# A change to a kernel

A Trainium2 kernel in raw Bass. Each change is traced through the code before it is run; then its result is given, and at the end why.

## The inputs

From the reference program:

~~~python
kernel_name = 'mk_gnn_preln_d4_gnn_r32_34ef06'
~~~

The reference program's inputs, by name, type and shape:

~~~text
x: float32 [3125, 256]
src: int32 [53125]
dst: int32 [53125]
edge_attr_4: float32 [53125, 4]
edge_attr_64: float32 [53125, 64]
L0_gnn_gamma: float32 [256]
L0_gnn_beta: float32 [256]
L0_gnn_W1: float32 [256, 256]
L0_gnn_a_src1: float32 [4, 64]
L0_gnn_a_dst1: float32 [4, 64]
L0_gnn_b1: float32 [256]
L0_gnn_W2: float32 [256, 256]
L0_gnn_a_src2: float32 [8, 32]
L0_gnn_a_dst2: float32 [8, 32]
L0_gnn_b2: float32 [256]
L0_gnn_Wu: float32 [512, 256]
L0_gnn_bu: float32 [256]
L1_gnn_mlp_w: float32 [5, 512, 256]
L1_gnn_mlp_b: float32 [5, 256]
L1_gnn_ew1: float32 [5, 1, 128]
L1_gnn_ew2: float32 [5, 3, 128]
L1_gnn_bn_g: float32 [5, 256]
L1_gnn_bn_b: float32 [5, 256]
L2_gnn_W: float32 [256, 256]
L2_gnn_b: float32 [256]
L3_gnn_W1: float32 [256, 576]
L3_gnn_b1: float32 [256]
L3_gnn_W2: float32 [256, 256]
L3_gnn_b2: float32 [256]
L3_gnn_W_ih: float32 [768, 256]
L3_gnn_b_ih: float32 [768]
L3_gnn_W_hh: float32 [768, 256]
L3_gnn_b_hh: float32 [768]
~~~

## The kernel

This version passes the check below. Parts that the changes do not touch are left out, as marked.

~~~python
from contextlib import ExitStack
import numpy as np
import concourse.bass as bass
from concourse import mybir
F32 = mybir.dt.float32
F16 = mybir.dt.float16
BF16 = mybir.dt.bfloat16
I32 = mybir.dt.int32
U32 = mybir.dt.uint32
ALU = mybir.AluOpType
ACT = mybir.ActivationFunctionType
AX = mybir.AxisListType
ET = mybir.EngineType
P = 128
# ... lines 15 to 21 left out
U = 4
GR = 128
NB = 4
S = GR * NB
# ... lines 26 to 75 left out
        self.engine, self.semaphore, self.base, self.n = engine, semaphore, 0, 0
# ... lines 77 to 102 left out
    _, values = nc.values_load_multi_w_load_instructions(
        table[0:1, bass.ds(at, count)], engines=[engine], min_val=0, max_val=top,
        skip_runtime_bounds_check_because="the table is clamped to this range when it is made")
    return values
def program(nc, a, out):
    top = ExitStack()
    with top:
        def sb(name, shape, dt, ctx=top):
            return ctx.enter_context(nc.sbuf_tensor(name, shape, dt))
        def ps(name, shape, dt, ctx):
            return ctx.enter_context(nc.psum_tensor(name, shape, dt))
# ... lines 114 to 134 left out
        iota_bf = sb("iota_bf", [P, P], BF16)
        ident_bf = sb("ident_bf", [P, P], BF16)
# ... lines 137 to 188 left out
        with ExitStack() as ctx:
# ... lines 190 to 198 left out
            hist = ps("hist", [P, NT], F32, ctx)
# ... lines 200 to 203 left out
            with nc.Block() as block:
# ... lines 205 to 225 left out
                def _(dve):
# ... lines 227 to 230 left out
                    o.did(nc.vector.tensor_copy(iota_bf[:], iota_i[:]))
# ... lines 232 to 235 left out
                    o.did(nc.vector.tensor_scalar(ident_bf[:], iota_row[:], pidx[:, 0:1], None, ALU.is_equal))
# ... lines 237 to 242 left out
                    with dve.Fori(0, HJ // HB) as b:
                        with_slot = bass.ds(b % 2, 1)
                        dve.wait_ge(hots_used, b + 1)
                        nc.vector.tensor_tensor(
                            lo_hot[:, with_slot].rearrange("p o j n -> p (o j) n"),
                            iota_bf[0:HP].unsqueeze(1).broadcast_to([HP, HB, P]),
                            lo_f[:, bass.ds(b * HB, HB)].unsqueeze(2).broadcast_to([HP, HB, P]), ALU.is_equal)
                        nc.vector.tensor_tensor(
                            hi_hot[:, with_slot].rearrange("p o j n -> p (o j) n"),
                            iota_bf[0:HP, 0:NT].unsqueeze(1).broadcast_to([HP, HB, NT]),
# ... lines 253 to 331 left out
        with ExitStack() as ctx:
# ... lines 333 to 370 left out
            sums = ps("c_sums", [P, 512], F32, ctx)
            first_all = ps("c_first_all", [P, 512], F32, ctx)
# ... lines 373 to 377 left out
            few = ps("few", [P, 512], F32, ctx)
            turned = [ps(f"turned{i}", [P, 512], F32, ctx) for i in range(4)]
# ... lines 380 to 599 left out
        with ExitStack() as ctx:
# ... lines 601 to 608 left out
            p_zT = [ps(f"p_zT{i}", [P, 2, P], F32, ctx) for i in range(2)]
            p_h = [ps(f"p_h{i}", [P, HD], F32, ctx) for i in range(2)]
            p_s = [ps(f"p_s{i}", [P, 2 * HW], F32, ctx) for i in range(2)]
            p_b = ps("p_b", [1, 1024], F32, ctx)
# ... lines 613 to 735 left out
        with ExitStack() as ctx:
# ... lines 737 to 739 left out
            with ExitStack() as inner:
# ... lines 741 to 752 left out
                hotT = sb("hotT", [P, U, P], F32, inner)
# ... lines 754 to 762 left out
                p_in = ps("p_in", [U * HW, P], F32, inner)
                p_run = ps("p_run", [P, U, HW], F32, inner)
                p_top = ps("p_top", [P, U, HW + 1], F32, inner)
                p_tab = ps("p_tab", [P, U, 2 * HW], F32, inner)
                p_out = [ps(f"p_out{q}", [P, 2, 512], F32, inner) for q in range(2)]
# ... lines 768 to 779 left out
                with nc.Block() as block:
# ... lines 781 to 800 left out
                    def _(act):
                        def indices(g, r):
                            nc.scalar.copy(idx[r][:], src_step[:, bass.ds(g * U, U)]).then_inc(idx_ready, 1)
                        def take_scores(g, r, i):
# ... lines 805 to 807 left out
                            nc.scalar.copy(scores[:].rearrange("p (u h) -> p u h", u=U), slots(r)).then_inc(scores_ready, 1)
# ... lines 809 to 818 left out
                        def node_hot(g, q, n):
# ... lines 820 to 824 left out
                            nc.scalar.activation(hotT[:], apart[:], ACT.Relu, bias=1.0, scale=-1.0).then_inc(hotT_ready, 1)
# ... lines 826 to 902 left out
                    def _(pe):
# ... lines 904 to 923 left out
                        def look_up(g, tile):
# ... lines 925 to 928 left out
                            for u in range(U):
                                m = nc.tensor.matmul(p_tab[:, u, :], hotT[:, u, :],
# ... lines 931 to 1135 left out
            with ExitStack() as inner:
# ... lines 1137 to 1140 left out
                p_val = [ps(f"p_val{v}", [P, 4, P], F32, inner) for v in range(2)]
                p_uni = [ps(f"p_uni{v}", [P, D], F32, inner) for v in range(2)]
# ... lines 1143 to 1147 left out
                p_fold = [ps(f"p_fold{v}", [P, 2 * D], F32, inner) for v in range(3)]
# ... lines 1149 to 1151 left out
                p_feat = ps("p_feat", [4 * NT, P], F32, inner)
# ... lines 1153 to 1156 left out
                with nc.Block() as block:
# ... lines 1158 to 1209 left out
                    def _(act):
                        act.wait_ge(feat_turned, 1)
                        nc.scalar.copy(feat[:, 0, :], p_feat[:]).then_inc(feat_high, 1)
                        act.wait_ge(feat_low, 1)
                        nc.scalar.mul(feat[:, 1, :], feat_rest[:], LO).then_inc(feat_ready, 1)
                        for t in range(NT + 2):
# ... lines 1216 to 1218 left out
                            if t >= 2:
# ... lines 1220 to 1222 left out
                                nc.scalar.copy(valT[:, (t - 2) % 5], p_val[t % 2][:]).then_inc(valT_ready, 1)
                        act.wait_ge(fold_ready, 1)
                        for m in range(2):
                            nc.scalar.copy(folded[:, m, 0:2 * D], p_fold[m][:])
                        nc.scalar.copy(folded[:, :, 2 * D:], p_fold[2][:].rearrange("p (m d) -> p m d", m=2)).then_inc(fold_taken, 1)
                        act.wait_ge(fold_ready, 2)
                        nc.scalar.copy(folded_bias[:, 0:2 * D], p_val[0][0:1].rearrange("p k d -> p (k d)"))
                        nc.scalar.copy(folded_bias[:, 2 * D:], p_val[1][0:1, 0:2].rearrange("p k d -> p (k d)")).then_inc(fold_taken, 1)
# ... lines 1231 to 1268 left out
        with ExitStack() as ctx:
# ... lines 1270 to 1276 left out
            p_hi = [ps(f"p_hi{m}", [P, W], F32, ctx) for m in range(2)]
            p_lo = [ps(f"p_lo{m}", [P, W], F32, ctx) for m in range(2)]
            p_new = [ps(f"p_new{m}", [P, W], F32, ctx) for m in range(2)]
            p_turn = [ps(f"l_p_turn{v}", [P, 2, P], F32, ctx) for v in range(2)]
# ... lines 1281 to 1380 left out
            with nc.Block() as block:
# ... lines 1382 to 1449 left out
                def _(act):
# ... lines 1451 to 1464 left out
                    with act.Fori(0, LAYERS) as l:
                        act.wait_ge(scales_ready, l + 1)
                        norm_piece(0)
                        for t in range(NT + 1):
                            if t % PT == 0 and t // PT + 2 == NT // PT:
                                edge_weights = ewT[:, bass.ds(l, 1)].rearrange("p o k c -> p (o k) c")
                                nc.scalar.copy(hT[:, :, FEAT:FEAT + 4], edge_weights)
# ... lines 1472 to 1551 left out
        with ExitStack() as ctx:
# ... lines 1553 to 1565 left out
            p_turn = [ps(f"g_p_turn{v}", [P, 2, P], F32, ctx) for v in range(2)]
            p_prod = [ps(f"g_p_prod{v}", [P, D], F32, ctx) for v in range(2)]
            p_conv = [ps(f"g_p_conv{v}", [P, 2, D], F32, ctx) for v in range(2)]
# ... lines 1569 to 1580 left out
            with nc.Block() as block:
# ... lines 1582 to 1610 left out
                def _(act):
                    apply_tiles(x_sb, hx, applied)
                    for t in range(NT + 1):
                        if t < NT:
                            act.wait_ge(hw_ready, t + 1)
                            nc.scalar.copy(hw_parts[:, t, 0, :], hx[:, t, :]).then_inc(high_ready, 1)
# ... lines 1617 to 1710 left out
        with ExitStack() as ctx:
# ... lines 1712 to 1718 left out
            with ExitStack() as inner:
                row_parts = sb("row_parts", [P, NT, 3, D], BF16, inner)
                attr_w = sb("attr_w", [P, D], F32, inner)
                with ExitStack() as inmost:
# ... lines 1723 to 1726 left out
                    p_turn = [ps(f"m_p_turn{v}", [P, 2, P], F32, inmost) for v in range(2)]
                    p_parts = [[ps(f"m_p_parts{v}{n}", [P, D], F32, inmost) for n in range(2)] for v in range(2)]
                    applied, turned, taken, products, row_ready, col_ready, col_out, w_zero, high_ready, rest_ready, mid_ready = (
                        sem("m_" + x) for x in ("applied", "turned", "taken", "products", "row_ready", "col_ready", "col_out", "w_zero",
                                                "high_ready", "rest_ready", "mid_ready"))
                    with nc.Block() as block:
                        @block.sync
                        def _(sp):
                            sp.dma_start(node_w[:], a["m_W1T"][0:2 * D].rearrange("(k p) d -> p k d", p=P)).then_inc(m_in, 16)
                            sp.dma_start(m_brow[:], a["m_b1"].partition_broadcast(P)).then_inc(m_in, 16)
                            for half in range(2):
                                sp.dma_start(attr_w[half * ED:(half + 1) * ED, :], a["m_W1T"][2 * D:]).then_inc(m_in, 16)
                            for part in range(5):
                                sp.wait_ge(col_ready, (part + 1) * 5)
                                sp.dma_start(col_dram.rearrange("(t p) d -> p t d", p=P)[:, part * 5:part * 5 + 5, :],
                                             col_part[:, part * 5:part * 5 + 5, :]).then_inc(col_out, 16)
                            sp.wait_ge(col_out, 80)
                            sp.wait_ge(w_zero, 1)
                        @block.gpsimd
                        def _(pool):
                            nc.gpsimd.memset(agg_sum[:], 0.0).then_inc(w_zero, 1)
                        @block.tensor
                        def _(pe):
                            def turn(t):
                                if t >= 2:
                                    pe.wait_ge(taken, t - 1)
                                pe.wait_ge(applied, t + 1)
                                for m in range(2):
                                    k = nc.tensor.transpose(p_turn[t % 2][:, m, :], h3[:, t, m * P:(m + 1) * P], ident[:])
                                k.then_inc(turned, 1)
                            turn(0)
                            pe.wait_ge(m_in, 64)
                            for t in range(NT):
                                if t + 1 < NT:
                                    turn(t + 1)
                                pe.wait_ge(taken, t + 1)
                                if t >= 2:
                                    pe.wait_ge(row_ready, t - 1)
                                    pe.wait_ge(col_ready, t - 1)
                                for n in range(2):
                                    for k in range(2):
                                        r = nc.tensor.matmul(p_parts[t % 2][n][:], h3T[:, k, t * P:(t + 1) * P], node_w[:, 2 * n + k, :],
                                                             start=(k == 0), stop=(k == 1))
                                r.then_inc(products, 1)
                        @block.scalar
                        def _(act):
                            apply_tiles(x_sb, h3, applied)
                            for t in range(NT + 1):
                                if t < NT:
                                    act.wait_ge(products, t + 1)
                                    nc.scalar.copy(col_part[:, t, :], p_parts[t % 2][1][:]).then_inc(col_ready, 1)
                                    act.wait_ge(row_ready, t + 1)
                                    nc.scalar.copy(row_parts[:, t, 0, :], row_f[:, t % 4, :]).then_inc(high_ready, 1)
                                if t >= 1:
                                    act.wait_ge(rest_ready, t)
                                    nc.scalar.copy(row_parts[:, t - 1, 1, :], row_f[:, (t - 1) % 4, :]).then_inc(mid_ready, 1)
                        @block.vector
                        def _(dve):
                            def take(t):
                                dve.wait_ge(turned, t + 1)
                                nc.vector.tensor_copy(h3T[:, :, t * P:(t + 1) * P], p_turn[t % 2][:]).then_inc(taken, 1)
                            take(0)
                            dve.wait_ge(m_in, 64)
                            for t in range(NT + 2):
                                if t + 1 < NT:
                                    take(t + 1)
                                if t < NT:
                                    dve.wait_ge(products, t + 1)
                                    nc.vector.tensor_tensor(row_f[:, t % 4, :], p_parts[t % 2][0][:], m_brow[:], ALU.add).then_inc(row_ready, 1)
                                if 1 <= t <= NT:
                                    dve.wait_ge(high_ready, t)
                                    own = row_f[:, (t - 1) % 4, :]
                                    nc.vector.tensor_tensor(own, own, row_parts[:, t - 1, 0, :], ALU.subtract).then_inc(rest_ready, 1)
                                if t >= 2:
                                    dve.wait_ge(mid_ready, t - 1)
                                    nc.vector.tensor_tensor(row_parts[:, t - 2, 2, :], row_f[:, (t - 2) % 4, :], row_parts[:, t - 2, 1, :], ALU.subtract)
                group_rows = [sb(f"m_group_rows{q}", [P, U, REC], I32, inner) for q in range(4)]
                attrs = [sb(f"m_attrs{q}", [P, U, ED], F32, inner) for q in range(2)]
                ends = [rows[:, :, ED:ED + ENDS] for rows in group_rows]
                idx = [sb(f"m_idx{q}", [P, 4], I32, inner) for q in range(2)]
                col_rows = [sb(f"col_rows{q}", [P, 4, D], F32, inner) for q in range(2)]
                msg = [sb(f"m_msg{q}", [P, 4, D], F32, inner) for q in range(2)]
                turn_hot = [sb(f"turn_hot{q}", [P, 4, P], BF16, inner) for q in range(2)]
                sum_hot = [sb(f"sum_hot{q}", [P, 4, P], F32, inner) for q in range(2)]
                hotT = [sb(f"m_hotT{q}", [P, 4, P], BF16, inner) for q in range(2)]
# ... lines 1812 to 1818 stand in the diff
                 added, local_ready) = (sem("e_" + x) for x in (
                     "idx_ready", "turn_hot_ready", "sum_hot_ready", "hotT_ps", "attrT_ps", "turned_sb", "pre_done", "pre_added", "msg_ready",
                     "sums_ready", "added", "local_ready"))
                rows_in = [sem(f"e_rows_in{q}") for q in range(2)]
                group_in = [sem(f"e_group_in{q}") for q in range(4)]
                attrs_ready = sem("e_attrs_ready")
                def two_pairs(engine, pair_of):
                    def both(j):
                        pair_of(j * 2, 2, j)
                        pair_of(j * 2 + 1, 0, j + 1)
                    looped(engine, (GL // 2 - 1) // 2, both)
                with nc.Block() as block:
                    @block.sync
                    def _(sp):
                        def load(g, slot):
                            sp.dma_start(group_rows[slot][:], rec_dram[bass.ds(g * (U * P), U * P), :].rearrange("(p u) c -> p u c", u=U)
                                         ).then_inc(group_in[slot], 16)
                        def load_over(g, slot):
                            sp.wait_ge(idx_ready, g - 1)
                            sp.wait_ge(local_ready, g - 1)
                            sp.wait_ge(attrs_ready, g - 1)
                            sp.nop().then_inc(waits_passed, 1)
                            load(g, slot)
                        for g in range(4):
                            load(g, g)
                        with sp.Fori(1, GL // 4) as j:
                            for slot in range(4):
                                load_over(j * 4 + slot, slot)
                        for g in range(GL // 4 * 4, GL):
                            load_over(g, g % 4)
                    @block.gpsimd
                    def _(pool):
                        def gather(g, q):
                            pool.wait_ge(idx_ready, g + 3)
                            pool.wait_ge(pre_added, g + 1)
                            pool.nop().then_inc(waits_passed, 1)
                            for u in range(4):
                                nc.gpsimd.indirect_dma_start(
                                    col_rows[q][:, u, :], None, col_dram,
                                    bass.IndirectOffsetOnAxis(ap=idx[q][:, u:u + 1].bitcast(U32), axis=0)).then_inc(rows_in[q], 16)
                        def pair_of(i):
                            gather(i * 2, 0)
                            gather(i * 2 + 1, 1)
                        looped(pool, GL // 2, pair_of)
# ... lines 1863 to 1868 stand in the diff
                            for v in range(2):
                                r = nc.tensor.transpose(p_attrT[:, v, :], attrs[q][:, 2 * v:2 * v + 2, :].rearrange("p u c -> p (u c)"), ident[:])
                            r.then_inc(attrT_ps, 1)
                            pe.wait_ge(turn_hot_ready, g + 1)
                            for u in range(4):
                                r = nc.tensor.transpose(p_hotT[:, u, :], turn_hot[q][:, u, :], ident_bf[:])
                            r.then_inc(hotT_ps, 1)
                        def products(g, q, i, tiles):
                            pe.wait_ge(turned_sb, g + 1)
                            pe.wait_ge(pre_added, g + 1)
                            for v in range(2):
                                for half in range(2):
                                    own = slice(half * ED, (half + 1) * ED)
                                    nc.tensor.matmul(p_pre[q][:, half, v, :], attrT[q][own, v, :], attr_w[own, :],
                                                     start=(v == 0), stop=False, skip_group_check=True)
                            for u in range(4):
                                for n in range(3):
                                    r = nc.tensor.matmul(p_pre[q][:, u % 2, u // 2, :], hotT[q][:, u, :],
                                                         row_parts[:, bass.ds(tiles[u], 1), n, :].rearrange("p o d -> p (o d)"),
                                                         start=False, stop=(u >= 2 and n == 2), skip_group_check=True)
                            r.then_inc(pre_done, 1)
                        def add_up(g, q):
                            pe.wait_ge(msg_ready, g + 1)
                            pe.wait_ge(sum_hot_ready, g + 1)
                            for v in range(2):
                                pe.wait_ge(added, g * 4 + 2 * v + 2)
                                for u in range(2):
                                    r = nc.tensor.matmul(p_sum[v][:, u, :], sum_hot[q][:, 2 * v + u, :], msg[q][:, 2 * v + u, :], start=True, stop=True)
                                r.then_inc(sums_ready, 1)
# ... lines 1898 to 1908 stand in the diff
                        two_pairs(pe, pair_of)
                        products(GL - 1, 1, GL // 2 - 1, read_registers(nc, by_src_table, SL - 4, 4, ET.PE, NT - 1))
                        add_up(GL - 2, 0)
                        add_up(GL - 1, 1)
                    @block.scalar
                    def _(act):
                        act.nop().then_inc(idx_ready, 2)
                        act.nop().then_inc(attrs_ready, 2)
                        def pack(g, q, slot, n):
                            act.wait_ge(group_in[slot], n * 16 + 16)
                            if not (isinstance(g, int) and g < 2):
                                act.wait_ge(attrT_ps, g + 1)
                            nc.scalar.copy(attrs[q][:], group_rows[slot][:, :, 0:ED].bitcast(F32)).then_inc(attrs_ready, 1)
                        def prepare(g, q, i, slot, n):
                            act.wait_ge(group_in[slot], n * 16 + 16)
                            if i is not None:
                                act.wait_ge(rows_in[q], i * 64)
                            nc.scalar.copy(idx[q][:], ends[slot][:, :, 0:1].rearrange("p u o -> p (u o)")).then_inc(idx_ready, 1)
                            act.wait_ge(attrT_ps, g + 3)
                            if i is not None:
                                act.wait_ge(pre_done, g - 1)
                            nc.scalar.copy(attrT[q][:], p_attrT[:])
                            act.wait_ge(hotT_ps, g + 1)
                            nc.scalar.copy(hotT[q][:], p_hotT[:]).then_inc(turned_sb, 1)
                        def finish(g, q):
                            act.wait_ge(pre_added, g + 3)
                            nc.scalar.activation(msg[q][:], msg[q][:], ACT.Relu).then_inc(msg_ready, 1)
                        def widen_hot(g, q):
                            act.wait_ge(turn_hot_ready, g + 1)
                            if not (isinstance(g, int) and g < 2):
                                act.wait_ge(sums_ready, g * 2 - 2)
                            nc.scalar.copy(sum_hot[q][:], turn_hot[q][:]).then_inc(sum_hot_ready, 1)
                        def pair_of(i, slot, n):
                            finish(i * 2, 0)
                            pack(i * 2 + 2, 0, slot, n)
                            widen_hot(i * 2 + 1, 1)
                            prepare(i * 2 + 2, 0, i + 1, slot, n)
                            finish(i * 2 + 1, 1)
                            pack(i * 2 + 3, 1, slot + 1, n)
                            widen_hot(i * 2 + 2, 0)
                            prepare(i * 2 + 3, 1, i + 1, slot + 1, n)
                        pack(0, 0, 0, 0)
                        pack(1, 1, 1, 0)
                        prepare(0, 0, None, 0, 0)
                        widen_hot(0, 0)
                        prepare(1, 1, None, 1, 0)
                        two_pairs(act, pair_of)
                        finish(GL - 2, 0)
                        widen_hot(GL - 1, 1)
                        finish(GL - 1, 1)
                    @block.vector
                    def _(dve):
                        TT, TS = nc.vector.tensor_tensor, nc.vector.tensor_scalar
                        dve.nop().then_inc(pre_added, 2)
                        dve.nop().then_inc(added, 4)
                        dve.nop().then_inc(local_ready, 2)
                        def choose(g, q, i, slot, n):
                            dve.wait_ge(group_in[slot], n * 16 + 16)
                            if i is not None:
                                dve.wait_ge(sum_hot_ready, g - 1)
                            TT(local[q][:], ends[slot][:, :, 1:2].rearrange("p u o -> p (u o)"), by_src_first[:, bass.ds(g * 4, 4)], ALU.subtract).then_inc(local_ready, 1)
                            dve.wait_ge(local_ready, g + 3)
                            if i is not None:
                                dve.wait_ge(hotT_ps, g - 1)
                            for u in range(4):
                                r = TS(turn_hot[q][:, u, :], iota_bf[:], local[q][:, u:u + 1], None, ALU.is_equal)
                            r.then_inc(turn_hot_ready, 1)
                        def banked(ap):
                            return ap[:].rearrange("p (v h) d -> p h v d", h=2)
                        def sum_parts(g, q, i):
                            dve.wait_ge(rows_in[q], i * 64 + 64)
                            dve.wait_ge(pre_done, g + 1)
                            if not is_first(g):
                                dve.wait_ge(sums_ready, g * 2 - 2)
                            for half in range(2):
                                r = TT(banked(msg[q])[:, half], banked(col_rows[q])[:, half], p_pre[q][:, half], ALU.add)
                            r.then_inc(pre_added, 1)
                        def add_sums(g, q, tiles):
                            for u in range(4):
                                if u % 2 == 0:
                                    dve.wait_ge(sums_ready, g * 2 + u // 2 + 1)
                                dve.wait_ge(added, g * 4 + u + 4)
                                own = agg_sum[:, bass.ds(tiles[u], 1), :].rearrange("p o d -> p (o d)")
                                TT(own, own, p_sum[u // 2][:, u % 2, :], ALU.add).then_inc(added, 1)
                        def work(g, q, i, tiles, slot, n):
                            choose(g + 2, q, i + 1, slot, n)
                            sum_parts(g + 1, 1 - q, i + q)
                            add_sums(g, q, tiles)
                        def pair_of(i, slot, n):
                            tiles = read_registers(nc, by_src_table, i * 8, 8, ET.DVE, NT - 1)
                            work(i * 2, 0, i, tiles[0:4], slot, n)
                            work(i * 2 + 1, 1, i, tiles[4:8], slot + 1, n)
                        choose(0, 0, None, 0, 0)
                        choose(1, 1, None, 1, 0)
                        sum_parts(0, 0, 0)
                        two_pairs(dve, pair_of)
                        tiles = read_registers(nc, by_src_table, SL - 8, 8, ET.DVE, NT - 1)
                        sum_parts(GL - 1, 1, GL // 2 - 1)
                        add_sums(GL - 2, 0, tiles[0:4])
                        add_sums(GL - 1, 1, tiles[4:8])
                        dve.wait_ge(added, SL + 4)
            wi = sb("m_wi", [P, 2, 3 * D], F32, ctx)
            wh = sb("m_wh", [P, 2, 3 * D], F32, ctx)
            b2 = sb("m_b2row", [P, 3 * D], F32, ctx)
            bi = sb("m_bi", [P, 3 * D], F32, ctx)
            bh = sb("m_bh", [P, 3 * D], F32, ctx)
            agg = [sb(f"u_agg{q}", [P, D], F32, ctx) for q in range(2)]
# ... lines 2016 to 2019 left out
            p_t = [ps(f"u_p_t{q}", [P, 2, P], F32, ctx) for q in range(2)]
            p_rz = [ps(f"u_p_rz{q}", [P, 2 * D], F32, ctx) for q in range(2)]
            p_n = [ps(f"u_p_n{q}", [P, 2 * D], F32, ctx) for q in range(2)]
# ... lines 2023 to 2034 left out
            with nc.Block() as block:
# ... lines 2036 to 2082 left out
                def _(act):
                    act.nop().then_inc(gates_ps, 1)
                    act.nop().then_inc(copies, 1)
                    def take_state(t, q):
                        nc.scalar.copy(hslot[q][:], h3T[:, :, bass.ds(t * P, P)]).then_inc(slot_ready, 1)
                    def take_sums(t, q):
                        act.wait_ge(turns, t + 1)
                        nc.scalar.copy(aggT[q][:], p_t[q][:]).then_inc(copies, 1)
# ... lines 2091 to 2175 left out
~~~

## The check

Each version is built for the chip and then run in the instruction-level simulator with its race detector on. The run must end, and the outputs must be finite and agree with the reference within bounds. A version can fail by a data race, a semaphore race, a deadlock, NaN or inf, wrong values, a read of memory that it has not written, or a refusal by the build. The simulator fills memory that was never written with NaN and refuses most reads of bytes that still belong to an earlier tile.

## Change 1, to the kernel above

~~~diff
--- before.py
+++ after.py
@@ -1812,7 +1812,8 @@
                 attrT = [sb(f"attrT{q}", [P, 2, P], F32, inner) for q in range(2)]
                 local = [sb(f"m_local{q}", [P, 4], F32, inner) for q in range(2)]
                 p_hotT = ps("p_hotT", [P, 4, P], BF16, inner)
-                p_attrT = ps("p_attrT", [P, 2, P], F32, inner)
+                p_attr_bank = ps("p_attr_bank", [P, 4, P], F32, inner)
+                p_attrT, p_spare = p_attr_bank[:, 0:2], p_attr_bank[:, 2:4]
                 p_pre = [ps(f"p_pre{q}", [P, 2, 2, D], F32, inner) for q in range(2)]
                 p_sum = [ps(f"p_sum{v}", [P, 2, D], F32, inner) for v in range(2)]
                 (idx_ready, turn_hot_ready, sum_hot_ready, hotT_ps, attrT_ps, turned_sb, pre_done, pre_added, msg_ready, sums_ready,
@@ -1863,6 +1864,9 @@
                     @block.tensor
                     def _(pe):
                         pe.nop().then_inc(attrT_ps, 2)
+                        def keep_clock(n):
+                            for _ in range(n):
+                                nc.tensor.matmul(p_spare[:, 0, :], ident_bf[:], iota_bf[:], start=True, stop=True)
                         def turn(g, q, slot, n):
                             pe.wait_ge(attrs_ready, g + 3)
                             pe.wait_ge(turned_sb, g)
@@ -1898,11 +1902,17 @@
                         def pair_of(i, slot, n):
                             tiles = read_registers(nc, by_src_table, i * 8 + 4, 8, ET.PE, NT - 1)
                             products(i * 2 + 1, 1, i, tiles[0:4])
+                            keep_clock(3)
                             turn(i * 2 + 2, 0, slot, n)
+                            keep_clock(3)
                             add_up(i * 2, 0)
+                            keep_clock(3)
                             products(i * 2 + 2, 0, i + 1, tiles[4:8])
+                            keep_clock(3)
                             turn(i * 2 + 3, 1, slot + 1, n)
+                            keep_clock(3)
                             add_up(i * 2 + 1, 1)
+                            keep_clock(3)
                         turn(0, 0, 0, 0)
                         products(0, 0, 0, read_registers(nc, by_src_table, 0, 4, ET.PE, NT - 1))
                         turn(1, 1, 1, 0)
~~~

### Trace

1. The diff, hunk by hunk.
- Hunk 1: `p_attrT` ([P,2,P] F32, 1 KiB per partition) becomes the view `p_attr_bank[:, 0:2]` of a [P,4,P] F32 tensor. `p_spare` is `[:, 2:4]`.
- Hunk 2: defines `keep_clock(n)`, n matmuls `ident_bf` × `iota_bf` into `p_spare[:, 0, :]` with `start=True, stop=True`, no wait and no increment.
- Hunk 3: six `keep_clock(3)` calls in the PE `pair_of`, one after each `products`, `turn` and `add_up`. No wait is removed.

2. Space. `p_attr_bank` is 4×128×4 = 2048 B, one bank. `p_pre[q]` is 2×2×D×4 B. `h3[:, t, m * P:(m + 1) * P]` with m in range(2) points to D = 256, so each is 4096 B and the two take 4 banks. Each `p_sum[v]` is 2048 B, 2 banks in all. `p_hotT` is 4×128×2 = 1024 B. In bytes: 1024 + 2048 + 8192 + 4096 = 15360 of 16384. With a bank of its own for `p_hotT` the count is 1+1+4+2 = 8 banks, which still fits. The allocator's placement rule is not printed.

3. Operands. Both inputs are BF16 [128,128] in SBUF, and the output is 128 fp32 columns in PSUM at bytes 1024–1535 of the tensor, inside one bank. `iota_bf` is written by `tensor_copy(iota_bf[:], iota_i[:])` and `ident_bf` by `tensor_scalar(ident_bf[:], ...)`, both in the first block, over all partitions. No line of this block writes either. The operands are legal and filled.

4. Does `start=True` spoil data? The Trainium skill, "PSUM — Partial Sum Buffer", states that a first matmul clears the written-bits of its whole bank, not the data. The other writers of this bank are the transposes into `p_attrT[:, v, :]`, single writes with no running sum. The accumulating group, with `start=False`, is in `p_pre[q]`, a separate tensor that fills its own banks. No printed line reads `p_spare`, so its values reach no output.

5. Does a spare matmul share the bank with a read on another engine? `p_attrT` holds bytes 0–1023 and `p_spare[:, 0, :]` bytes 1024–1535 of the same 2 KiB bank, on all 128 partitions, so on all four quadrants. The reader is ScalarE in `prepare`: `act.wait_ge(attrT_ps, g + 3)`, then `nc.scalar.copy(attrT[q][:], p_attrT[:])`. The completion signal is `turned_sb`, raised by the `hotT` copy that follows. Before the change, PE touched this bank only in `turn`, behind `pe.wait_ge(turned_sb, g)`.

6. Start of trip i = 0. The prologue `turn(1, ...)` brings `attrT_ps` to 2+2 = 4, which releases the copy in `prepare(1)`. PE enters `products(1)` with `pe.wait_ge(turned_sb, 2)`, met only after `prepare(1)` ends. The first `keep_clock(3)` follows that wait, and the next read of the bank needs `attrT_ps` ≥ 5, which only `turn(2)` gives. This call is ordered on both sides.

7. Second call, i = 0. `turn(2, 0, ...)` writes `p_attrT` and raises `attrT_ps` to 5. It then waits `turn_hot_ready` ≥ 3 and transposes into `p_hotT`, and `keep_clock(3)` issues with no further wait. In `prepare(2)` the copy needs `group_in`, `rows_in[0]` ≥ 64, `attrT_ps` ≥ 5 and `pre_done` ≥ 1. None of these comes after the spare matmuls, so the copy may start before them. In the other direction, `turn_hot_ready` ≥ 3 comes from `choose(2)`, which waits on `group_in`, `sum_hot_ready` ≥ 1, `local_ready` ≥ 5 and `hotT_ps` ≥ 1. None depends on the copy in `prepare(2)`. PE first waits for `turned_sb` ≥ 3 in `products(2)`. The write and the read are unordered.

8. Third call, i = 0. `add_up(0, 0)` waits `msg_ready` ≥ 1, `sum_hot_ready` ≥ 1 and `added` ≥ 2 and 4. `finish(0)` and `widen_hot(0)` stand before `prepare(2)` in ScalarE's stream, and `added` starts at 4. These three matmuls also fall inside the window of the same copy.

9. Rest of the trip and later trips. After `products(2)` (`turned_sb` ≥ 3) the call is ordered as in step 6. After `turn(3)` (`attrT_ps` = 6) and after `add_up(1)` (`finish(1)` and `widen_hot(1)` precede `prepare(3)`) the window is open until `turned_sb` ≥ 4. At i = 5, `turn(12)` gives `attrT_ps` = 15 and the closing wait is `turned_sb` ≥ 13, the same gap. The last `turn` of the last trip is `turn(GL - 1)` and repeats it. GL and `looped` are left out. Four of six calls per trip are exposed.

10. Consequence. The same page states that a TensorE write and a ScalarE read on one bank and quadrant collide even on disjoint columns, and that PSUM is to be guarded by bank, not by address. The bytes here are disjoint and the bank is shared.

11. Semaphores and hangs. The added matmuls neither wait nor increment, so every count stays as before and no cycle can form.

12. Weighing. Space, operands, written-bits and semaphore counts close. The missing order between `keep_clock` after `turn(2)` and the ScalarE copy of `p_attrT` in `prepare(2)` holds on every schedule, from the first trip. Wrong values in `attrT` would only follow from that collision, so they rank below it. A pass would need a detector that compares bytes alone, but the check counts a PSUM bank conflict as a race. The forecast is a failure by PSUM bank conflict in trip i = 0.

Verdict before the run: it fails with a data race (chance of passing: 10 in 100).

### Result

The version failed with a data race.

~~~text
PsumBankConflict: PSUM bank conflict (core 0): Activation READ(p_attr_bank) and the earlier PE WRITE(p_attr_bank) both use PSUM bank 1, partitions 0-31, and nothing orders them: the earlier instruction is PE instruction #8588 and engine Activation is only synchronized with PE instructions through #8574.
Prior Instruction I-11163 :  PE Matmult out=[dt.float32@p_attr_bank_set+256:[[512, 128], [1, 128]]] in=[dt.bfloat16@iota_bf_set:[[128, 128], [1, 128]], dt.bfloat16@ident_bf_set:[[128, 128], [1, 128]]] start_tensor_calc=True stop_tensor_calc=True tile_size=(128, 128) tile_position=(0, 0) 
Current Instruction I-12255 : ACT TensorCopy wait:S[e_pre_done]>=1 out=[dt.float32@attrT0_set:[[256, 128], [1, 256]]] in=[dt.float32@p_attr_bank_set:[[512, 128], [1, 256]]] 
~~~

## Trying a fix

Step 7 already found this fault. The message's PE write is a `keep_clock` output at +256 of `p_attr_bank`; its Activation read is `prepare(2)`'s copy, `e_pre_done` >= 1. PE #8588 lies beyond #8574, the last PE instruction known to Activation. Four calls need a bank that PE owns.

~~~diff
--- before.py
+++ after.py
@@ -1865,7 +1865,7 @@
                     def _(pe):
                         pe.nop().then_inc(attrT_ps, 2)
-                        def keep_clock(n):
+                        def keep_clock(n, owned):
                             for _ in range(n):
-                                nc.tensor.matmul(p_spare[:, 0, :], ident_bf[:], iota_bf[:], start=True, stop=True)
+                                nc.tensor.matmul(owned, ident_bf[:], iota_bf[:], start=True, stop=True)
                         def turn(g, q, slot, n):
                             pe.wait_ge(attrs_ready, g + 3)
@@ -1903,15 +1903,19 @@
                             tiles = read_registers(nc, by_src_table, i * 8 + 4, 8, ET.PE, NT - 1)
                             products(i * 2 + 1, 1, i, tiles[0:4])
-                            keep_clock(3)
+                            keep_clock(3, p_spare[:, 0, :])
                             turn(i * 2 + 2, 0, slot, n)
-                            keep_clock(3)
+                            pe.wait_ge(added, i * 8 + 2)
+                            keep_clock(3, p_sum[0][:, 0, 0:P])
                             add_up(i * 2, 0)
-                            keep_clock(3)
+                            pe.wait_ge(pre_added, i * 2 + 3)
+                            keep_clock(3, p_pre[0][:, 0, 0, 0:P])
                             products(i * 2 + 2, 0, i + 1, tiles[4:8])
-                            keep_clock(3)
+                            keep_clock(3, p_spare[:, 0, :])
                             turn(i * 2 + 3, 1, slot + 1, n)
-                            keep_clock(3)
+                            pe.wait_ge(added, i * 8 + 6)
+                            keep_clock(3, p_sum[0][:, 0, 0:P])
                             add_up(i * 2 + 1, 1)
-                            keep_clock(3)
+                            pe.wait_ge(pre_added, i * 2 + 4)
+                            keep_clock(3, p_pre[1][:, 0, 0, 0:P])
                         turn(0, 0, 0, 0)
                         products(0, 0, 0, read_registers(nc, by_src_table, 0, 4, ET.PE, NT - 1))
~~~

After each `turn`, `added` shows that VectorE has left `p_sum[0]`; after each `add_up`, `pre_added` shows the same for `p_pre[q]`. Real products overwrite the spare values, with `start=True` clearing the bits first, before the next read. The waits repeat counts that the following or preceding code already needs, so no deadlock should form. Space is unchanged. The remaining risk is a wrong count or an unforeseen limit on the added waits. Chance of passing: 88 in 100.

The patched version passed the check.

The run confirms that all six `keep_clock(3)` calls of `pair_of` can stay once each writes a bank that PE owns; the patched version was not run on a chip. The patch cures the fault. The two waits on `added` repeat an order that `turn_hot_ready` already brings. The two waits on `pre_added` repeat an order that `msg_ready` already brings. No run tested one wait alone.

## Why change 1 failed

The deciding rule is in the Trainium skill, "PSUM — Partial Sum Buffer": two engines on one bank and quadrant collide even on disjoint columns, with error status 1004 and mostly wrong data for the reader. A chip meets this fault whenever the two accesses overlap in time. Before the change, every PE write to the bank of `p_attrT` in the loop stood between `pe.wait_ge(turned_sb, g)` and the `attrT_ps` increment.

The trace in hindsight. The forecast was right. Step 7 decided it, naming the copy in `prepare(2)`; step 8 added the second unordered call. The recount holds: 15360 B, eight banks, `attrT_ps` at 5 after `turn(2)` and 15 after `turn(12)`, four exposed calls of six per trip.

Step 2 inferred D = 256 and rested on an unprinted placement rule, and the build accepted the layout. Step 3 rested on lines of the first block that are partly left out, and step 9 on unprinted `GL` and `looped`; the message reports only a conflict of the first trip. The doubt in step 12 is settled: the detector compares banks. The patched version leaves the first and fourth calls on `p_spare` and passes, which agrees with steps 6 and 9 that these two are ordered.

To carry over. When filler PE writes go into the spare columns of a PSUM bank that another engine reads, check that each one stands after the wait on the previous read's completion and before the increment that releases the next read. Disjoint columns in one bank and quadrant give no protection.
